# A change to a kernel

A Trainium2 kernel in raw Bass. Each change is traced through the code before it is run; then its result is given, and at the end why.

## The inputs

The reference program's inputs, by name, type and shape:

~~~text
L0_attn_a_hidden_states: float32 [8, 512, 128]
L0_attn_a_q_w: float32 [128, 128]
L0_attn_a_k_w: float32 [128, 128]
L0_attn_a_v_w: float32 [128, 128]
L0_attn_a_b_w: float32 [4, 128]
L0_attn_a_q_cw: float32 [128, 4]
L0_attn_a_k_cw: float32 [128, 4]
L0_attn_a_v_cw: float32 [128, 4]
L0_attn_a_fir_short_w: float32 [4, 32, 5]
L0_attn_a_fir_long_w: float32 [4, 32, 64]
L0_attn_a_mlp1_w: float32 [128, 144]
L0_attn_a_mlp1_b: float32 [128]
L0_attn_a_mlp2_w: float32 [4, 128]
L0_attn_a_mlp2_b: float32 [4]
L0_attn_a_logit_temp: float32 [1]
L0_attn_a_conv_res_logit: float32 [4]
L0_attn_a_norm_w: float32 [32]
L0_attn_a_o_w: float32 [128, 128]
L0_attn_b_WQ: float32 [128, 128]
L0_attn_b_WK: float32 [128, 128]
L0_attn_b_WV: float32 [128, 128]
L0_attn_b_WO: float32 [128, 128]
L0_ffn_w_router: float32 [128, 32]
L0_ffn_w_gate: float32 [32, 128, 128]
L0_ffn_w_up: float32 [32, 128, 128]
L0_ffn_w_down: float32 [32, 128, 128]
~~~

## The kernel

This version passes the check below. Parts that the changes do not touch are left out, as marked.

~~~python
from contextlib import ExitStack
import numpy as np
import concourse.bass as bass
from concourse import mybir
F32 = mybir.dt.float32
BF16 = mybir.dt.bfloat16
I32 = mybir.dt.int32
ALU = mybir.AluOpType
ACT = mybir.ActivationFunctionType
AX = mybir.AxisListType
P = 128
B, L, D = 8, 512, 128
T = B * L
NT = T // P
TB = L // P
H, DK = 4, 32
C = 32
G = T // C
GB = L // C
TAPS = 4
PROB_FLOOR = 0.02
KL = 64
LN_EPS = 1e-5
RING = 4
class Jobs:
    def __init__(self):
        self.n = 0
        self.named = {}
    def next(self, *name):
        i = self.n
        self.n += 1
        if name:
            self.named[name] = i
        return i
    def done(self, *name):
        return self.named[name] + 1
def rows(dram, cols):
    return dram.rearrange("(t p) d -> p t d", p=P)
def attn_a(nc, sems, s_x, x_in, x_out, w, cst):
    NTR = 8
    ctx = ExitStack()
    with ctx:
        R = ctx.enter_context(nc.sbuf_tensor("a_regions", [P, 11, 4096], F32))
        xnT = ctx.enter_context(nc.sbuf_tensor("a_xnT", [P, B, L + TAPS - 1], F32))
        def reg(i, n=1):
            return R[:, i:i + n, :].rearrange("p a b -> p (a b)")
        small = lambda name, shape, dt=F32: ctx.enter_context(nc.sbuf_tensor("a_" + name, shape, dt))
        ident = small("ident", [P, P])
# ... lines 49 to 53 left out
        bk = small("bk", [P, 2, G])
        wo = small("wo", [P, P])
        masks = small("masks", [P, 3, C])
        wbig = small("wbig", [P, 3, P])
        hdr = small("hdr", [P, 16])
        X = reg(9).rearrange("p (t d) -> p t d", t=NT)
        xn = reg(10).rearrange("p (t d) -> p t d", t=NT)
        stats6 = reg(6)[:, 0:NT * 6].rearrange("p (t s) -> p t s", s=6)
        WC = reg(8)[:, 0:12 * P].rearrange("p (s j c) -> p s j c", s=3, j=TAPS)
        CWB = reg(7)[:, 12 * P:24 * P].rearrange("p (s j c) -> p s j c", s=3, j=TAPS)
        WQKV = reg(7)[:, 24 * P:27 * P].rearrange("p (s c) -> p s c", s=3)
        bwT = reg(7)[:, 27 * P:27 * P + H]
        VT = reg(3)
        VH = reg(4).rearrange("p (g d) -> p g d", d=DK)
        vE = reg(5).rearrange("p (t c) -> p t c", c=P)
        vO = reg(6).rearrange("p (t c) -> p t c", c=P)
        FT = reg(1, 2).rearrange("p (r t c) -> p r t c", r=2, t=NT)
        TR = reg(9, 2).rearrange("p (r c f m) -> p r c f m", r=NTR, c=8, f=2)
        LS = reg(9).rearrange("p (g d) -> p g d", d=DK)
        LLG = reg(10).rearrange("p (g d) -> p g d", d=DK)
        KQ = reg(1, 2).rearrange("p (g s c) -> p g s c", s=2, c=C)
        VK = reg(5, 2).rearrange("p (g s c) -> p g s c", s=2, c=C)
        AK = reg(7, 2).rearrange("p (g s c) -> p g s c", s=2, c=C)
        MS = reg(3).rearrange("p (g c) -> p g c", c=C)
        ME = reg(0).rearrange("p (h r c) -> p h r c", h=H, r=C)
        TI = reg(3).rearrange("p (r h c) -> p h r c", h=H, r=C)
        TIr = reg(3).rearrange("p (r n) -> p r n", r=C)
        TMP = reg(5).rearrange("p (h n) -> p h n", h=H)
        TT = reg(0).rearrange("p (g c) -> p g c", c=C)
        AT = reg(3).rearrange("p (g c) -> p g c", c=C)
        SS = reg(0).rearrange("p (g c) -> p g c", c=C)
        DH = reg(3).rearrange("p (g c) -> p g c", c=C)
        QKH = reg(6).rearrange("p (i s g c) -> p i s g c", i=4, s=2, c=C)
        w1s = small("w1s", [P, H, P])
        w2p = small("w2p", [P, DK])
        NW = 8 + 3 + 2 * H + 1 + H
        XS = [LS, LLG, DH, VH]
        SQX = [AK[:, :, 1, :], VK[:, :, 1, :], AK[:, :, 1, :], AK[:, :, 1, :]]
        ST = KQ[:, :, 0, :]
        STT = VK[:, :, 1, :]
        H1 = [reg(0)[:, i * L:(i + 1) * L] for i in range(8)]
        LG = reg(2).rearrange("p (g s) -> p g s", s=DK)
        OH = reg(1).rearrange("p (g d) -> p g d", d=DK)
        O2 = reg(7).rearrange("p (g d) -> p g d", d=DK)
        OSQ = LLG
        OT = reg(9)
        OSCR = reg(7)[:, 3584:4096]
        groups = ((0, 4), (4, 6), (6, 8))
        XR = xnT[:, :, :].rearrange("p b l -> p (b l)")[:, 0:T].rearrange("p (t d) -> p t d", d=D)
# ... lines 103 to 105 left out
        PR = sm[:, 0:512].rearrange("p (g k) -> p g k", k=4)
        R1, R2 = sm[:, 512:512 + G], sm[:, 640:640 + G]
        O3 = sm[:, 1024:1536].rearrange("p (g d) -> p g d", d=DK)
        w1x, bw, flip = (wbig[:, i, :] for i in range(3))
        banks_a = [ctx.enter_context(nc.psum_tensor(f"a_pa{i}", [P, 512], F32)) for i in range(RING)]
        banks_v = [ctx.enter_context(nc.psum_tensor(f"a_pv{i}", [P, 512], F32)) for i in range(RING)]
        sem = lambda name: sems.enter_context(nc.semaphore("a_" + name))
        pe_a, pe_v = sem("pe_a"), sem("pe_v")
        act_job, dve_job = sem("act_job"), sem("dve_job")
        s_w, s_out = sem("s_w"), sem("s_out")
        s_t = [sem(f"s_t{i}") for i in range(NTR)]
        s_pad, s_bw, s_wc, s_ln, s_sd, s_rs = (sem(n) for n in ("pad", "bw", "wc", "ln", "sd", "rs"))
        s_vo, s_voz, s_sq, s_nrm, s_kh, s_dve, s_pool, s_beta, s_vk, s_msb, s_el, s_elp, s_tz = (
            sem(n) for n in ("vo", "voz", "sq", "nrm", "kh", "dve", "pool", "beta", "vk", "msb", "el", "elp", "tz"))
        s_beta0, s_beta1, s_scan, s_kt, s_ss, s_rd, s_bk, s_r2 = (sem(n) for n in ("beta0", "beta1", "scan", "kt", "ss", "rd", "bk", "r2"))
        s_st, s_sqx, s_l2, s_stt, s_hdr2, s_e, s_ex, s_mix, s_ms, s_rms, s_o, s_oT, s_w1s, s_elim, s_bst, s_p, s_pl, s_o2 = (
            sem(n) for n in ("st", "sqx", "l2", "stt", "hdr2", "e", "ex", "mix", "ms", "rms", "o", "oT", "w1s", "elim", "bst", "p", "pl", "o2"))
        JA, JV = Jobs(), Jobs()
        NSLAB = P // 8
        block = ctx.enter_context(nc.Block())
        def eliminate(eng, hs, chain, last):
            n = hs.stop - hs.start
            eng.wait_ge(act_job, JA.done("me", C // 4 - 1))
            eng.wait_ge(s_tz, 1)
            for j in range(C - 1):
                r, c = C - 1 - j, j + 1
                tmp = TMP[:, hs, 0:r * c].rearrange("p h (r c) -> p h r c", c=c)
                if j:
                    eng.wait_ge(chain, 2 * j)
                eng.tensor_tensor(tmp, ME[:, hs, j + 1:C, j:j + 1].to_broadcast([P, n, r, c]),
                                  TI[:, hs, j:j + 1, 0:c].to_broadcast([P, n, r, c]), ALU.mult).then_inc(chain, 1)
                eng.wait_ge(chain, 2 * j + 1)
                ins = eng.tensor_tensor(TI[:, hs, j + 1:C, 0:c], TI[:, hs, j + 1:C, 0:c], tmp, ALU.add)
                if j < C - 2:
                    ins.then_inc(chain, 1)
            ins.then_inc(last, 1)
        def gate_pe(pe, bank_a, bank_v):
            def logits(b):
                bank = bank_v("lg", b)
                pe.wait_ge(act_job, JA.done("h1", b, H - 1))
                for h in range(H):
                    mm = pe.matmul(bank[DK * h:DK * h + DK, :], w2p[:, :], H1[(b * H + h) % 8], start=True, stop=True)
                mm.then_inc(pe_v, 1)
            for b in range(B):
                for h in range(H):
# ... lines 151 to 153 left out
                    pe.matmul(bank[:, :], w1x, xnT[:, b, TAPS - 1:], start=True, stop=False)
                    pe.matmul(bank[:, :], w1s[:, h, :], STT[:, b * GB:(b + 1) * GB, :], start=False, stop=True).then_inc(pe_a, 1)
                if b:
                    logits(b - 1)
            logits(B - 1)
            for b in range(B):
                bank = bank_v("o", b)
                pe.wait_ge(s_oT, b + 1)
                for j in range(TB):
                    t = b * TB + j
                    mm = pe.matmul(bank[:, j * P:(j + 1) * P], OT[:, t * P:(t + 1) * P], wo[:, :], start=True, stop=True)
                mm.then_inc(pe_v, 1)
        def gate_act(act, bank, copy):
            act.wait_ge(act_job, JA.done("ku", B - 1))
            act.wait_ge(pe_a, JA.done("ku", B - 1))
            act.activation(SQX[0], XS[0], ACT.Square).then_inc(s_sqx, 1)
            act.wait_ge(pe_v, JV.done("qa", G // 8 - 1))
            act.activation(SQX[1], XS[1], ACT.Square).then_inc(s_sqx, 1)
            act.wait_ge(s_r2, 1)
# ... lines 173 to 189 left out
            def exps(n):
                b0, b1 = groups[n]
                gs = slice(b0 * GB, b1 * GB)
                act.wait_ge(s_e, n + 1)
                act.activation(PR[:, gs, :], PR[:, gs, :], ACT.Exp, scale=hdr[:, 10:11]).then_inc(s_ex, 1)
            def squares(n):
                b0, b1 = groups[n]
                for b in range(b0, b1):
                    gs = slice(b * GB, b * GB + GB)
                    act.wait_ge(s_mix, b + 1)
                    act.activation(OSQ[:, gs, :], OH[:, gs, :], ACT.Square).then_inc(s_o, 1)
                act.wait_ge(s_ms, n + 1)
                act.activation(R1[:, b0 * GB:b1 * GB], R1[:, b0 * GB:b1 * GB], ACT.Sqrt, bias=eps[:, 0:1], scale=1.0 / DK).then_inc(s_rms, 1)
            for b in range(B):
                for h in range(H):
                    if b >= 2 and h == 0:
                        act.wait_ge(pe_v, JV.done("lg", b - 2))
                    act.activation(H1[(b * H + h) % 8], bank("h1", b, h)[:, :], ACT.Gelu_apprx_tanh,
                                   bias=hdr[:, 7:8]).then_inc(act_job, 1)
# ... lines 209 to 215 left out
        def gate_pool(pool):
            pool.wait_ge(dve_job, JV.done("scan", GB - 2))
            pool.memset(ST[:, :, 16:], 0.0).then_inc(s_bst, 1)
            for b in range(B):
# ... lines 220 to 223 left out
                if b:
                    pool.wait_ge(s_o2, b)
                pool.tensor_tensor(O2[:, gs, :], XS[1][:, gs, :], PR[:, gs, 1:2].to_broadcast([P, GB, DK]), ALU.mult).then_inc(s_pl, 1)
                pool.tensor_tensor(O3, XS[3][:, gs, :], PR[:, gs, 3:4].to_broadcast([P, GB, DK]), ALU.mult).then_inc(s_pl, 1)
                pool.wait_ge(s_pl, 2 * b + 2)
                pool.tensor_tensor(O2[:, gs, :], O2[:, gs, :], O3, ALU.add).then_inc(s_o2, 1)
        @block.tensor
        def _(pe):
            def bank_a(*name):
                i = JA.next(*name)
                if i >= RING:
                    pe.wait_ge(act_job, i - RING + 1)
                return banks_a[i % RING]
            def bank_v(*name):
                i = JV.next(*name)
                if i >= RING:
                    pe.wait_ge(dve_job, i - RING + 1)
                return banks_v[i % RING]
            pe.wait_ge(s_w, 16 * NW)
            for b in range(B):
                bank = bank_a("xnT", b)
                for j in range(TB):
                    pe.wait_ge(s_ln, b * TB + j + 1)
                    mm = pe.transpose(bank[:, j * P:(j + 1) * P], xn[:, b * TB + j, :], ident[:, :])
                mm.then_inc(pe_a, 1)
            pe.wait_ge(s_wc, 2)
            pe.wait_ge(s_pad, 3)
            for b in range(B):
                bank = bank_a("v", b)
                pe.wait_ge(act_job, JA.done("xnT", b))
                for j in range(TAPS):
                    mm = pe.matmul(bank[:, :], WC[:, 2, j, :], xnT[:, b, j:j + L], start=j == 0, stop=j == TAPS - 1)
                mm.then_inc(pe_a, 1)
            pe.wait_ge(s_bw, 1)
            for b in range(B):
                bank = bank_v("beta", b)
                pe.matmul(bank[:, :], bw, xnT[:, b, TAPS - 1:], start=True, stop=True).then_inc(pe_v, 1)
            for b in range(B):
                bank = bank_a("vE", b)
                pe.wait_ge(act_job, JA.done("v", b))
                for j in range(TB):
                    t = b * TB + j
                    mm = pe.transpose(bank[:, j * P:(j + 1) * P], VT[:, t * P:(t + 1) * P], ident[:, :])
                mm.then_inc(pe_a, 1)
            pe.wait_ge(s_voz, 1)
            pe.wait_ge(s_vo, 32)
            for s in range(NSLAB):
                bank = bank_a("fir", s)
                pe.wait_ge(s_t[s % NTR], 16 * (s // NTR + 1))
                for c in range(8):
                    for half in range(2):
                        mm = pe.matmul(bank[:, (2 * c + half) * NT:(2 * c + half + 1) * NT],
                                       TR[:, s % NTR, c, :, :].rearrange("p f m -> p (f m)"), (vO, vE)[half][:, :, 8 * s + c],
                                       start=True, stop=True)
                mm.then_inc(pe_a, 1)
            pe.wait_ge(act_job, JA.done("fir", NSLAB - 1))
            for k in range(2 * B):
                bank = bank_v("firT", k)
                for j in range(4):
                    mm = pe.transpose(bank[:, j * P:(j + 1) * P], FT[:, j % 2, 2 * k + j // 2, :], flip)
                mm.then_inc(pe_v, 1)
            for b in range(B):
                for s in range(2):
                    bank = bank_a("kq", s, b)
# ... lines 288 to 290 left out
            for q in range(G // 8):
                bank = bank_v("kk", q)
                pe.wait_ge(act_job, JA.done("kq", 1, q // 2))
                for g in range(8 * q, 8 * q + 8):
                    for h in range(H):
                        e = slice(DK * h, DK * h + DK)
                        mm = pe.matmul(bank[e, (g % 8) * 64:(g % 8) * 64 + 64], KQ[e, g, 0, :],
                                       KQ[e, g, :, :].rearrange("p s c -> p (s c)"), start=True, stop=True)
                mm.then_inc(pe_v, 1)
            pe.wait_ge(s_msb, B)
            for q in range(C // 4):
# ... lines 302 to 322 left out
            for q in range(G // 8):
                pe.wait_ge(act_job, JA.done("uw", q))
                bank = bank_v("qa", q)
                for g in range(8 * q, 8 * q + 8):
                    for h in range(H):
                        e = slice(DK * h, DK * h + DK)
                        mm = pe.matmul(bank[e, (g % 8) * 64:(g % 8) * 64 + 64], VK[e, g, 1, :],
                                       AK[e, g, :, :].rearrange("p s c -> p (s c)"), start=True, stop=True)
                mm.then_inc(pe_v, 1)
                if q % 2 == 1:
                    bank = bank_a("ku", q // 2)
# ... lines 334 to 340 left out
            for i in range(1, GB - 1):
# ... lines 342 to 346 left out
                for b in range(B):
                    for h in range(H):
                        e = slice(DK * h, DK * h + DK)
                        mm = pe.matmul(bank[e, b * C:(b + 1) * C], AT[e, b * GB + i, :], SS[e, b * GB + i, :],
                                       start=True, stop=True)
                mm.then_inc(pe_v, 1)
            pe.wait_ge(dve_job, JV.done("scan", GB - 2))
            for b in range(B):
                bank = bank_v("dh", b)
                for i in range(GB):
                    g = b * GB + i
                    for h in range(H):
# ... lines 359 to 362 left out
                        mm = pe.matmul(o, AK[e, g, 0, :], VK[e, g, 0, :], start=i == 0, stop=True)
                mm.then_inc(pe_v, 1)
            gate_pe(pe, bank_a, bank_v)
        @block.sync
        def _(sp):
            xr = rows(x_in, D)
            for i in range(B):
                sp.dma_start(X[:, i * TB:(i + 1) * TB, :], xr[:, i * TB:(i + 1) * TB, :]).then_inc(s_x[i], 16)
            sp.dma_start(ident[:, :], cst["ident"]).then_inc(s_w, 16)
            sp.dma_start(flip, cst["flip"]).then_inc(s_w, 16)
            sp.dma_start(masks[:, :, :], cst["masks"]).then_inc(s_w, 16)
            sp.dma_start(WQKV, w["qkvT"]).then_inc(s_w, 16)
            sp.dma_start(CWB.rearrange("p s j c -> p (s j c)"),
                         bass.AP(tensor=w["cw"].tensor, offset=0, ap=[[0, P], [1, 12 * P]])).then_inc(s_w, 16)
            sp.dma_start(bwT, w["bT"]).then_inc(s_w, 16)
            sp.dma_start(w1x, w["w1xT"]).then_inc(s_w, 16)
            sp.dma_start(wo[:, :], w["oT"]).then_inc(s_w, 16)
            sp.dma_start(w2p[:, 0:4], w["w2T"]).then_inc(s_w, 16)
            sp.dma_start(hdr[:, 0:4], bass.AP(tensor=w["b2"].tensor, offset=0, ap=[[0, P], [1, 4]])).then_inc(s_w, 16)
            sp.dma_start(hdr[:, 4:5], bass.AP(tensor=w["temp"].tensor, offset=0, ap=[[0, P], [1, 1]])).then_inc(s_w, 16)
            for h in range(H):
                e = slice(DK * h, DK * h + DK)
                sp.dma_start(hdr[e, 5:6], bass.AP(tensor=w["res"].tensor, offset=h, ap=[[0, DK], [1, 1]])).then_inc(s_w, 16)
                sp.dma_start(hdr[e, 6:7], w["norm"]).then_inc(s_w, 16)
            sp.dma_start(hdr[:, 7:8], w["b1"]).then_inc(s_w, 16)
            sp.wait_ge(s_w1s, 1)
            for h in range(H):
                sp.dma_start(w1s[DK * h:DK * h + 16, h, :], w["w1sT"]).then_inc(s_w, 16)
            for s in range(NSLAB):
                if s == 0:
                    sp.wait_ge(s_ln, NT)
                elif s == NTR // 2:
                    sp.wait_ge(pe_a, JA.done("xnT", B - 1))
                elif s >= NTR:
                    sp.wait_ge(pe_a, JA.done("fir", s - NTR))
                src = bass.AP(tensor=w["fir"].tensor, offset=8 * s * 2 * 192,
                              ap=[[1, P], [192, 16], [1, 64]])
                sp.dma_start(TR[:, s % NTR, :, :, :].rearrange("p c f m -> p (c f) m"), src).then_inc(s_t[s % NTR], 16)
            sp.wait_ge(pe_v, JV.done("lg", B - 1))
            for b in range(B):
                sp.dma_start(XR[:, b * TB:(b + 1) * TB, :], xr[:, b * TB:(b + 1) * TB, :]).then_inc(s_x[b], 16)
# ... lines 404 to 409 left out
        def _(pool):
# ... lines 411 to 414 left out
            pool.memset(w1s[:, :, :], 0.0).then_inc(s_w1s, 1)
            pool.memset(xnT[:, :, 0:TAPS - 1], 0.0).then_inc(s_pad, 2)
            pool.wait_ge(s_w, 16 * NW)
            for s in range(3):
                for j in range(TAPS):
                    ins = pool.tensor_tensor(WC[:, s, j, :], WQKV[:, s, :], CWB[:, s, j, :], ALU.mult)
            ins.then_inc(s_wc, 2)
            pool.wait_ge(s_sd, 1)
            pool.memset(vO[0:64, :, :].rearrange("p (b j) c -> p b j c", j=TB)[:, :, 0, :], 0.0).then_inc(s_voz, 1)
            pool.wait_ge(act_job, JA.done("vE", B - 1))
            pool.dma_start(vO[64:128, :, :], vE[0:64, :, :]).then_inc(s_vo, 16)
            pool.dma_start(vO[0:64, :, :].rearrange("p (b j) c -> p b j c", j=TB)[:, :, 1:, :],
                           vE[64:128, :, :].rearrange("p (b j) c -> p b j c", j=TB)[:, :, 0:TB - 1, :]).then_inc(s_vo, 16)
            pool.wait_ge(s_bk, 1)
            for b in range(B):
                gs = slice(b * GB, b * GB + GB)
# ... lines 431 to 444 left out
        def _(act):
            jobs = Jobs()
            def bank(name, *rest):
                i = jobs.next()
                assert JA.named[(name, *rest)] == i, (name, rest)
                act.wait_ge(pe_a, i + 1)
                return banks_a[i % RING]
            def copy(out, in_):
                return act.activation(out, in_, ACT.Copy)
            act.wait_ge(s_pad, 3)
            act.wait_ge(s_sd, 1)
            act.activation(rstd[:, :], mv[:, :, 1], ACT.Sqrt, bias=eps[:, 0:1]).then_inc(s_rs, 1)
            for b in range(B):
                copy(xnT[:, b, TAPS - 1:], bank("xnT", b)[:, :]).then_inc(act_job, 1)
            for b in range(B):
                act.activation(VT[:, b * L:(b + 1) * L], bank("v", b)[:, :], ACT.Silu).then_inc(act_job, 1)
            for b in range(B):
                copy(vE[:, b * TB:(b + 1) * TB, :].rearrange("p t c -> p (t c)"), bank("vE", b)[:, :]).then_inc(act_job, 1)
            for s in range(NSLAB):
                src = bank("fir", s)[:, :].rearrange("p (c r t) -> p c r t", c=8, r=2)
                for half in range(2):
                    ins = copy(FT[:, half, :, 8 * s:8 * s + 8].rearrange("p t c -> p c t"), src[:, :, half, :])
                ins.then_inc(act_job, 1)
            act.wait_ge(s_beta0, 1)
            act.activation(beta[:, :], beta[:, :], ACT.Sigmoid).then_inc(s_beta1, 1)
            act.wait_ge(pe_v, JV.done("firT", 2 * B - 1))
            for b in range(B + 1):
                if b < B:
                    for s in range(2):
# ... lines 474 to 486 left out
            def ku(b):
                copy(KQ[:, b * GB:(b + 1) * GB, 0, :], bank("ku", b)[:, :].rearrange("p (g c) -> p g c", c=C)).then_inc(act_job, 1)
            for q in range(G // 8):
                copy(VK[:, 8 * q:8 * q + 8, :, :].rearrange("p g s c -> p (g s c)"), bank("uw", q)[:, :]).then_inc(act_job, 1)
            for b in range(B):
                ku(b)
            gate_act(act, bank, copy)
        @block.vector
        def _(dve):
            jobs = Jobs()
            link_n = [0]
            def link(ins):
                link_n[0] += 1
                ins.then_inc(s_dve, 1)
                dve.wait_ge(s_dve, link_n[0])
            def bank(name, *rest):
                i = jobs.next()
                assert JV.named[(name, *rest)] == i, (name, rest)
                dve.wait_ge(pe_v, i + 1)
                return banks_v[i % RING]
            bc = lambda ap, n=GB: ap.to_broadcast([P, n, C])
# ... lines 508 to 517 left out
            for t in range(NT):
                dve.tensor_scalar(xn[:, t, :], X[:, t, :], mv[:, t, 0:1], rstd[:, t:t + 1], ALU.subtract, ALU.mult).then_inc(s_ln, 1)
            dve.wait_ge(s_w, 16 * NW)
            dve.tensor_copy(bw.rearrange("p (h r) -> p h r", h=H), bwT.to_broadcast([P, H, DK])).then_inc(s_bw, 1)
            for b in range(B):
                if b:
# ... lines 524 to 530 left out
                dve.transpose(VH[:, b * GB:(b + 1) * GB, :].rearrange("p g d -> p (g d)"), VT[:, b * L:(b + 1) * L])
            dve.wait_ge(s_beta1, 1)
            dve.tensor_scalar(beta[:, :], beta[:, :], 1e-6, None, ALU.max).then_inc(s_beta, 1)
            for k in range(2 * B):
                src = bank("firT", k)[:, :].rearrange("p (r f m) -> p r f m", r=4, f=2)
                for f in range(2):
                    ins = dve.transpose((LLG, LS)[f][:, 8 * k:8 * k + 8, :].rearrange("p (r i) d -> p r (i d)", i=2), src[:, :, f, :])
                ins.then_inc(dve_job, 1)
            for b in range(B + 1):
                gs = slice(b * GB, b * GB + GB)
                if b < B:
# ... lines 542 to 561 left out
            for q in range(G // 8):
                gs = slice(8 * q, 8 * q + 8)
                kk = bank("kk", q)[:, :].rearrange("p (g s c) -> p g s c", g=8, s=2)
                dve.tensor_tensor(MS[:, gs, :], kk[:, :, 0, :], masks[:, 0:1, :].to_broadcast([P, 8, C]), ALU.mult)
                dve.tensor_tensor(AK[:, gs, 0, :], kk[:, :, 1, :], masks[:, 1:2, :].to_broadcast([P, 8, C]), ALU.mult).then_inc(dve_job, 1)
            dve.wait_ge(pe_a, JA.done("me", C // 4 - 1))
            link(dve.memset(reg(3), 0.0))
# ... lines 569 to 572 left out
            for q in range(G // 8):
                gs = slice(8 * q, 8 * q + 8)
                qa = bank("qa", q)[:, :].rearrange("p (g s c) -> p g s c", g=8, s=2)
                dve.tensor_tensor(KQ[:, gs, 1, :], KQ[:, gs, 1, :], qa[:, :, 0, :], ALU.subtract)
                dve.tensor_tensor(AT[:, gs, :], masks[:, 2:3, :].to_broadcast([P, 8, C]), qa[:, :, 1, :], ALU.subtract).then_inc(dve_job, 1)
                if q == 0:
                    dve.wait_ge(dve_job, JV.done("kk", G // 8 - 1))
# ... lines 580 to 678 left out
E_ = 32
F = 128
CAP = -(-T * 5 // (4 * E_))
SLOTS = E_ * CAP
CH = 4
CT = CH * CAP // P
def moe(nc, sems, s_x, x0, x_in, x_out, w, cst, xbuf, ybuf, tag, first):
    ctx = ExitStack()
    with ctx:
        sb = lambda name, shape, dt=F32: ctx.enter_context(nc.sbuf_tensor(f"{tag}_{name}", shape, dt))
        sem = lambda name: sems.enter_context(nc.semaphore(f"{tag}_{name}"))
        X, XT = sb("X", [P, NT, D]), sb("XT", [P, NT, D])
        tr = sb("tr", [P, SLOTS])
        wg, wu, wd = (sb(n, [P, E_, F]) for n in ("wg", "wu", "wd"))
        BR = sb("BR", [P, SLOTS // P, D])
        YA, YB = sb("YA", [P, E_, D]), sb("YB", [CAP - P, E_, D])
        GY = BR[:, 0:NT, :]
        wr, ident, eps = sb("wr", [P, E_]), sb("ident", [P, P]), sb("eps", [P, 1])
# ... lines 697 to 700 left out
        LG, EX = sb("LG", [P, NT, E_]), sb("EX", [P, NT, E_])
        OH, PO = sb("OH", [P, NT, E_], BF16), sb("PO", [P, NT, E_], BF16)
# ... lines 703 to 707 left out
        banks_a = [ctx.enter_context(nc.psum_tensor(f"{tag}_pa{i}", [P, 512], F32)) for i in range(RING)]
        banks_v = [ctx.enter_context(nc.psum_tensor(f"{tag}_pv{i}", [P, 512], F32)) for i in range(RING)]
        pe_a, pe_v, act_job, dve_job = (sem(n) for n in ("pe_a", "pe_v", "act_job", "dve_job"))
        s_gy = [sem(f"gy{b}") for b in range(B)]
        s_c, s_w, s_z, s_zf, s_sd, s_rs, s_ln, s_dve, s_bf, s_lg, s_ex, s_oh, s_idx, s_sc, s_sg, s_y, s_xs, s_out = (
            sem(n) for n in ("c", "w", "z", "zf", "sd", "rs", "ln", "dve", "bf", "lg", "ex", "oh", "idx", "sc", "sg", "y", "xs", "out"))
        JA, JV = Jobs(), Jobs()
# ... lines 715 to 717 left out
            def bank_a(*name):
                i = JA.next(*name)
                if i >= RING:
                    pe.wait_ge(act_job, i - RING + 1)
                return banks_a[i % RING]
            def bank_v(*name):
                i = JV.next(*name)
                if i >= RING:
                    pe.wait_ge(dve_job, i - RING + 1)
                return banks_v[i % RING]
# ... lines 728 to 749 left out
            def down(e):
                if e % 2 == 0:
                    down.bank = bank_a("y", e // 2)
                o = (e % 2) * 2 * D
                pe.wait_ge(dve_job, JV.done("gu", e))
                pe.matmul(down.bank[:, o:o + D], hT[:, e % 4, 0:P], wd[:, e, :], start=True, stop=True)
                mm = pe.matmul(down.bank[0:CAP - P, o + D:o + 2 * D], hT[:, e % 4, P:CAP], wd[:, e, :], start=True, stop=True)
                if e % 2:
                    mm.then_inc(pe_a, 1)
            def turn(c):
                pe.wait_ge(s_x[c], x0 + 32)
                for k in range(0, CT, 4):
                    bank = bank_a("bt", c, k)
                    for j in range(k, min(k + 4, CT)):
                        mm = pe.transpose(bank[:, (j - k) * P:(j - k + 1) * P], BR[:, CT * c + j, :], ident[:, :])
                    mm.then_inc(pe_a, 1)
# ... lines 766 to 828 left out
            def bank(name, *rest):
                i = jobs.next()
                assert JA.named[(name, *rest)] == i, (name, rest)
                act.wait_ge(pe_a, i + 1)
                return banks_a[i % RING]
            def copy(out, in_):
                return act.activation(out, in_, ACT.Copy)
# ... lines 836 to 842 left out
            def turn(c):
                for k in range(0, CT, 4):
                    n = min(4, CT - k) * P
                    if c == 0 and k == 0:
                        act.wait_ge(pe_v, JV.done("lg", 1))
                    copy(tr[:, (c * CT + k) * P:(c * CT + k) * P + n], bank("bt", c, k)[:, 0:n]).then_inc(act_job, 1)
            def y(q):
                src = bank("y", q)[:, :].rearrange("p (e s d) -> p e s d", e=2, s=2)
                copy(YA[:, 2 * q:2 * q + 2, :], src[:, :, 0, :])
                copy(YB[:, 2 * q:2 * q + 2, :], src[0:CAP - P, :, 1, :]).then_inc(act_job, 1)
# ... lines 853 to 867 left out
            def link(ins):
                link_n[0] += 1
                ins.then_inc(s_dve, 1)
                dve.wait_ge(s_dve, link_n[0])
            def bank(name, *rest):
                i = jobs.next()
                assert JV.named[(name, *rest)] == i, (name, rest)
                dve.wait_ge(pe_v, i + 1)
                return banks_v[i % RING]
# ... lines 877 to 941 left out
HB, DB = 16, D // 16
CLAMP = 1e5
Q_PART = (0, 0, 1, 1, 0, 2)
K_PART = (0, 1, 0, 1, 2, 0)
NTERM = len(Q_PART)
MAXROW = NTERM * DB
SEC = (0, 512, 896, 1152)
PW = 1280
def attn_b(nc, sems, s_x, x0, x_in, x_out, w, cst, stack):
    ctx = ExitStack()
    with ctx:
        sb = lambda name, shape, dt=F32: ctx.enter_context(nc.sbuf_tensor(f"b_{name}", shape, dt))
        sem = lambda name: sems.enter_context(nc.semaphore(f"b_{name}"))
        X = sb("X", [P, NT, D])
        xn, xnT = sb("xn", [P, 2 * TB, D]), sb("xnT", [P, 2, L])
        wp = sb("wp", [P, 5, D])
        rope = sb("rope", [P, 4, L])
        WO = sb("WO", [P, D])
        ident, eps = sb("ident", [P, P]), sb("eps", [P, 1])
        identb, mqf, mq, mk = sb("identb", [P, P], BF16), sb("mqf", [P, 2, P]), sb("mq", [P, P], BF16), sb("mk", [P, P], BF16)
        mv, stats6, rstd = sb("mv", [P, NT, 2]), sb("stats6", [P, NT, 6]), sb("rstd", [P, NT])
        RT = sb("RT", [P, 2, 2, L])
        PS = sb("PS", [P, 2, 2, 3, L], BF16)
        QS, KS = sb("QS", [P, 2, HB, L], BF16), sb("KS", [P, 2, HB, L], BF16)
        zr = sb("zr", [3, L], BF16)
        VX = sb("VX", [P, 3, TB, HB, 32])
        PB = sb("PB", [P, 8, PW])
        MX, MR = sb("MX", [P, TB, HB]), sb("MR", [P, TB, HB])
        N3 = sb("N3", [P, TB, 3, HB], BF16)
        NMT = sb("NMT", [3 * HB, L], BF16)
        OT, RC, OTK, OTT = sb("OT", [P, 2, L]), sb("RC", [P, TB, 4]), sb("OTK", [P, TB, D]), sb("OTT", [P, L])
        banks_a = [ctx.enter_context(nc.psum_tensor(f"b_pa{i}", [P, 512], F32)) for i in range(RING)]
        banks_v = [ctx.enter_context(nc.psum_tensor(f"b_pv{i}", [P, 512], F32)) for i in range(RING)]
        pe_a, pe_v, act_job, dve_job = (sem(n) for n in ("pe_a", "pe_v", "act_job", "dve_job"))
        (s_c, s_set, s_cb, s_sd, s_rs, s_ln, s_dve, s_pool, s_ps, s_nm, s_cp, s_cd, s_qz, s_vx, s_out) = (
            sem(n) for n in ("c", "set", "cb", "sd", "rs", "ln", "dve", "pool", "ps", "nm", "cp", "cd", "qz", "vx", "out"))
# ... lines 978 to 980 left out
        JA, JV = Jobs(), Jobs()
        NC = 5
        LOADS = 16 * (2 * NTERM + 1)
# ... lines 984 to 1007 left out
        def load(sp, b):
            s = b % 2
            sp.wait_ge(s_st[s], 32 * (b // 2 + 1))
            sp.wait_ge(s_set, 3)
            sp.wait_ge(s_qz, 1)
            if b >= 2:
                sp.wait_ge(pe_a, JA.done("sc", b - 2, HB - 1, 2))
            for t in range(NTERM):
                e = slice(DB * t, DB * t + DB)
                for k, (S, part) in enumerate(((QS, Q_PART), (KS, K_PART))):
                    sp.dma_start(S[e, s, :, :], stack[s, k, part[t]].rearrange("(h d) t -> d h t", d=DB)).then_inc(s_ld[s], 16)
            sp.dma_start(QS[MAXROW:MAXROW + 3, s, :, :], zr[:, None, :].to_broadcast([3, HB, L])).then_inc(s_ld[s], 16)
# ... lines 1020 to 1022 left out
            def bank_a(*name):
                i = JA.next(*name)
                if i >= RING:
                    pe.wait_ge(act_job, i - RING + 1)
                return banks_a[i % RING]
            def bank_v(*name):
                i = JV.next(*name)
                if i >= RING:
                    pe.wait_ge(dve_job, i - RING + 1)
                return banks_v[i % RING]
# ... lines 1033 to 1153 left out
            def link(ins):
                link_n[0] += 1
                ins.then_inc(s_pool, 1)
                pool.wait_ge(s_pool, link_n[0])
            def clamp(n):
                b, h = n // HB, n % HB
                pool.wait_ge(act_job, JA.done("sc", b, h, 0))
                e = PB[:, h % 8, 0:512]
                pool.tensor_scalar(e, e, 1.0, None, ALU.min).then_inc(s_cp, 1)
# ... lines 1163 to 1180 left out
        def _(act):
            jobs = Jobs()
            def bank(name, *rest):
                i = jobs.next()
                assert JA.named[(name, *rest)] == i, (name, rest)
                act.wait_ge(pe_a, i + 1)
                return banks_a[i % RING]
            def copy(out, in_):
                return act.activation(out, in_, ACT.Copy)
# ... lines 1190 to 1193 left out
            for step, b, i in steps():
# ... lines 1195 to 1218 left out
                elif step == "out":
                    if b:
                        act.wait_ge(pe_v, JV.done("out", b - 1))
                    copy(OTT[:, :], bank("oT", b)[:, :]).then_inc(act_job, 1)
        @block.vector
        def _(dve):
            jobs = Jobs()
            link_n = [0]
            def link(ins):
                link_n[0] += 1
                ins.then_inc(s_dve, 1)
                dve.wait_ge(s_dve, link_n[0])
            def bank(name, *rest):
                i = jobs.next()
                assert JV.named[(name, *rest)] == i, (name, rest)
                dve.wait_ge(pe_v, i + 1)
                return banks_v[i % RING]
            def clamp(n):
                b, h = n // HB, n % HB
                dve.wait_ge(act_job, JA.done("sc", b, h, 2))
                e = PB[:, h % 8, 512:PW]
                dve.tensor_scalar(e, e, 1.0, None, ALU.min).then_inc(s_cd, 1)
# ... lines 1241 to 1252 left out
            for step, b, i in steps():
                s = b % 2
                if step == "project":
                    if b >= 2:
                        dve.wait_ge(pe_a, JA.done("xT", b - 2))
                    for t in range(b * TB, b * TB + TB):
                        dve.tensor_scalar(xn[:, t % (2 * TB), :], X[:, t, :], mv[:, t, 0:1], rstd[:, t:t + 1],
                                          ALU.subtract, ALU.mult).then_inc(s_ln, 1)
                    if b:
                        dve.wait_ge(s_ps, 2 * b)
# ... lines 1263 to 1283 left out
                elif step == "norm":
# ... lines 1285 to 1290 left out
                    dve.tensor_tensor(OTK[:, :, 4 * DB * i:4 * DB * (i + 1)].rearrange("p t (j d) -> p t j d", j=4),
                                      src[:, :, :, 0:DB], RC[:, :, :].to_broadcast([P, TB, 4, DB]), ALU.mult).then_inc(dve_job, 1)
                elif step == "out":
                    xb = X[:, b * TB:(b + 1) * TB, :].rearrange("p t d -> p (t d)")
                    dve.tensor_tensor(xb, xb, bank("out", b)[:, :], ALU.add).then_inc(dve_job, 1)
def layers(nc, x_in, x_out, wa, wb, wf, ca, cb, cf):
    x1, x2, x3 = (nc.dram_tensor(f"x{i}", [T, D], F32).ap() for i in (1, 2, 3))
    xbuf = nc.dram_tensor("xbuf", [SLOTS + T, D], F32).ap()
    ybuf = nc.dram_tensor("ybuf", [SLOTS + 1, D], F32).ap()
    stack = nc.dram_tensor("stack", [2, 2, 3, P, L], BF16).ap()
    with ExitStack() as sems:
        s_x = [sems.enter_context(nc.semaphore(f"batch{b}")) for b in range(B)]
        attn_a(nc, sems, s_x, x_in, x1, wa, ca)
        moe(nc, sems, s_x, 32, x1, x2, wf, cf, xbuf, ybuf, "f1", True)
        attn_b(nc, sems, s_x, 64, x2, x3, wb, cb, stack)
        moe(nc, sems, s_x, 80, x3, x_out, wf, cf, xbuf, ybuf, "f2", False)
def kernel(**inputs):
# ... lines 1308 to 1310 left out
    a = {n[len("L0_attn_a_"):]: np.asarray(v) for n, v in inputs.items() if n.startswith("L0_attn_a_")}
    b = {n[len("L0_attn_b_"):]: np.asarray(v) for n, v in inputs.items() if n.startswith("L0_attn_b_")}
    f = {n[len("L0_ffn_w_"):]: np.asarray(v) for n, v in inputs.items() if n.startswith("L0_ffn_w_")}
    fir = np.zeros((P, 2, 3 * KL), np.float32)
    fir[:, 0, KL:2 * KL] = a["fir_long_w"].reshape(P, KL)
    fir[:, 1, 2 * KL - 5:2 * KL] = a["fir_short_w"].reshape(P, 5)
    swap = np.arange(D) ^ 1
    weights = {
        "a": {"qkvT": np.stack([a["q_w"].T, a["k_w"].T, a["v_w"].T], axis=1),
# ... lines 1320 to 1333 left out
    later = np.where(q > p, -1e30, 0.0)
    ident = p == q
    constants = {
        "a": {"ident": ident, "flip": q == 64 * (p // 64) + 63 - p % 64,
              "masks": np.stack([-1.0 * (r > c), 1.0 * (c >= r), 1.0 * (c == r)], axis=1)},
        "b": {"ident": ident, "causal": np.stack([later, later.T], axis=1),
              "rope": np.stack([cos / np.sqrt(DB), sin / np.sqrt(DB), cos, sin], axis=1)},
        "f": {"ident": ident, "tri": p <= q, "rank": np.tile(np.arange(E_, 0, -1), (P, 1)),
# ... lines 1342 to 1345 left out
    def given(name, array):
        arrays[name] = np.ascontiguousarray(array)
        return nc.dram_tensor(name, array.shape, mybir.dt.from_np(array.dtype), kind="ExternalInput").ap()
    x_ap = given("in_x_dram", x)
    w = {k: {n: given(f"in_{k}_{n}_dram", v) for n, v in d.items()} for k, d in weights.items()}
    cst = {k: {n: given(f"const_{k}_{n}_dram", v.astype(np.float32)) for n, v in d.items()} for k, d in constants.items()}
    out = nc.dram_tensor("out_0_dram", (T, D), F32, kind="ExternalOutput").ap()
# ... lines 1353 to 1356 left out
~~~

## The check

Each version is built for the chip and then run in the instruction-level simulator with its race detector on. The run must end, and the outputs must be finite and agree with the reference within bounds. A version can fail by a data race, a semaphore race, a deadlock, NaN or inf, wrong values, a read of memory that it has not written, or a refusal by the build. The simulator fills memory that was never written with NaN and refuses most reads of bytes that still belong to an earlier tile. The race detector takes semaphore waits and drains, with what follows from them, as order. Queue order serves between TensorE's matmuls and transposes, except in the row-tile case below; on another engine it does not order a compute instruction's write after an earlier compute instruction's read, whatever the distance. It also counts as data races, when nothing orders them, two engines on one PSUM bank and 32-partition quadrant, reads included; two matmuls from different row tiles of one tiling mode into one bank and quadrant; and two Pool instructions in which different Q7 cores both read or both write the same 16 partitions, the cores being counted from each operand's start partition. A wait on an engine's compute instruction covers its earlier compute instructions. Most reads of SBUF or PSUM bytes last written under another tensor's name are refused, padding included.

## Change 1, to the kernel above

~~~diff
--- before.py
+++ after.py
@@ -37,7 +37,7 @@
 def rows(dram, cols):
     return dram.rearrange("(t p) d -> p t d", p=P)
 def attn_a(nc, sems, s_x, x_in, x_out, w, cst):
-    NTR = 8
+    NTR = 4
     ctx = ExitStack()
     with ctx:
         R = ctx.enter_context(nc.sbuf_tensor("a_regions", [P, 11, 4096], F32))
@@ -54,7 +54,7 @@
         bk = small("bk", [P, 2, G])
         wo = small("wo", [P, P])
         masks = small("masks", [P, 3, C])
-        wbig = small("wbig", [P, 3, P])
+        wbig = small("wbig", [P, 2, P])
         hdr = small("hdr", [P, 16])
         X = reg(9).rearrange("p (t d) -> p t d", t=NT)
         xn = reg(10).rearrange("p (t d) -> p t d", t=NT)
@@ -67,8 +67,7 @@
         VH = reg(4).rearrange("p (g d) -> p g d", d=DK)
         vE = reg(5).rearrange("p (t c) -> p t c", c=P)
         vO = reg(6).rearrange("p (t c) -> p t c", c=P)
-        FT = reg(1, 2).rearrange("p (r t c) -> p r t c", r=2, t=NT)
-        TR = reg(9, 2).rearrange("p (r c f m) -> p r c f m", r=NTR, c=8, f=2)
+        TR = reg(1, 2).rearrange("p (r h d n) -> p r h d n", r=NTR, h=H, d=4)
         LS = reg(9).rearrange("p (g d) -> p g d", d=DK)
         LLG = reg(10).rearrange("p (g d) -> p g d", d=DK)
         KQ = reg(1, 2).rearrange("p (g s c) -> p g s c", s=2, c=C)
@@ -86,7 +85,7 @@
         QKH = reg(6).rearrange("p (i s g c) -> p i s g c", i=4, s=2, c=C)
         w1s = small("w1s", [P, H, P])
         w2p = small("w2p", [P, DK])
-        NW = 8 + 3 + 2 * H + 1 + H
+        NW = 7 + 3 + 2 * H + 1 + H
         XS = [LS, LLG, DH, VH]
         SQX = [AK[:, :, 1, :], VK[:, :, 1, :], AK[:, :, 1, :], AK[:, :, 1, :]]
         ST = KQ[:, :, 0, :]
@@ -106,7 +105,7 @@
         PR = sm[:, 0:512].rearrange("p (g k) -> p g k", k=4)
         R1, R2 = sm[:, 512:512 + G], sm[:, 640:640 + G]
         O3 = sm[:, 1024:1536].rearrange("p (g d) -> p g d", d=DK)
-        w1x, bw, flip = (wbig[:, i, :] for i in range(3))
+        w1x, bw = (wbig[:, i, :] for i in range(2))
         banks_a = [ctx.enter_context(nc.psum_tensor(f"a_pa{i}", [P, 512], F32)) for i in range(RING)]
         banks_v = [ctx.enter_context(nc.psum_tensor(f"a_pv{i}", [P, 512], F32)) for i in range(RING)]
         sem = lambda name: sems.enter_context(nc.semaphore("a_" + name))
@@ -121,7 +120,7 @@
         s_st, s_sqx, s_l2, s_stt, s_hdr2, s_e, s_ex, s_mix, s_ms, s_rms, s_o, s_oT, s_w1s, s_elim, s_bst, s_p, s_pl, s_o2 = (
             sem(n) for n in ("st", "sqx", "l2", "stt", "hdr2", "e", "ex", "mix", "ms", "rms", "o", "oT", "w1s", "elim", "bst", "p", "pl", "o2"))
         JA, JV = Jobs(), Jobs()
-        NSLAB = P // 8
+        NSLAB = DK // 4
         block = ctx.enter_context(nc.Block())
         def eliminate(eng, hs, chain, last):
             n = hs.stop - hs.start
@@ -268,20 +267,15 @@
             pe.wait_ge(s_voz, 1)
             pe.wait_ge(s_vo, 32)
             for s in range(NSLAB):
-                bank = bank_a("fir", s)
                 pe.wait_ge(s_t[s % NTR], 16 * (s // NTR + 1))
-                for c in range(8):
-                    for half in range(2):
-                        mm = pe.matmul(bank[:, (2 * c + half) * NT:(2 * c + half + 1) * NT],
-                                       TR[:, s % NTR, c, :, :].rearrange("p f m -> p (f m)"), (vO, vE)[half][:, :, 8 * s + c],
-                                       start=True, stop=True)
-                mm.then_inc(pe_a, 1)
-            pe.wait_ge(act_job, JA.done("fir", NSLAB - 1))
-            for k in range(2 * B):
-                bank = bank_v("firT", k)
-                for j in range(4):
-                    mm = pe.transpose(bank[:, j * P:(j + 1) * P], FT[:, j % 2, 2 * k + j // 2, :], flip)
-                mm.then_inc(pe_v, 1)
+                for half in range(2):
+                    bank = bank_v("fir", s, half)
+                    for d in range(4):
+                        for h in range(H):
+                            mm = pe.matmul(bank[DK * h:DK * h + DK, d * P:(d + 1) * P],
+                                           (vO, vE)[half][:, :, DK * h + 4 * s + d], TR[:, s % NTR, h, d, :],
+                                           start=True, stop=True)
+                    mm.then_inc(pe_v, 1)
             for b in range(B):
                 for s in range(2):
                     bank = bank_a("kq", s, b)
@@ -369,7 +363,6 @@
             for i in range(B):
                 sp.dma_start(X[:, i * TB:(i + 1) * TB, :], xr[:, i * TB:(i + 1) * TB, :]).then_inc(s_x[i], 16)
             sp.dma_start(ident[:, :], cst["ident"]).then_inc(s_w, 16)
-            sp.dma_start(flip, cst["flip"]).then_inc(s_w, 16)
             sp.dma_start(masks[:, :, :], cst["masks"]).then_inc(s_w, 16)
             sp.dma_start(WQKV, w["qkvT"]).then_inc(s_w, 16)
             sp.dma_start(CWB.rearrange("p s j c -> p (s j c)"),
@@ -389,15 +382,11 @@
             for h in range(H):
                 sp.dma_start(w1s[DK * h:DK * h + 16, h, :], w["w1sT"]).then_inc(s_w, 16)
             for s in range(NSLAB):
-                if s == 0:
-                    sp.wait_ge(s_ln, NT)
-                elif s == NTR // 2:
-                    sp.wait_ge(pe_a, JA.done("xnT", B - 1))
-                elif s >= NTR:
-                    sp.wait_ge(pe_a, JA.done("fir", s - NTR))
-                src = bass.AP(tensor=w["fir"].tensor, offset=8 * s * 2 * 192,
-                              ap=[[1, P], [192, 16], [1, 64]])
-                sp.dma_start(TR[:, s % NTR, :, :, :].rearrange("p c f m -> p (c f) m"), src).then_inc(s_t[s % NTR], 16)
+                if s >= NTR:
+                    sp.wait_ge(pe_v, JV.done("fir", s - NTR, 1))
+                src = bass.AP(tensor=w["fir"].tensor, offset=16 * s * 2 * 192 + P - 1,
+                              ap=[[-1, P], [192, 32], [1, 64]])
+                sp.dma_start(TR[:, s % NTR].rearrange("p h d (f m) -> p (h d f) m", f=2), src).then_inc(s_t[s % NTR], 16)
             sp.wait_ge(pe_v, JV.done("lg", B - 1))
             for b in range(B):
                 sp.dma_start(XR[:, b * TB:(b + 1) * TB, :], xr[:, b * TB:(b + 1) * TB, :]).then_inc(s_x[b], 16)
@@ -460,14 +449,9 @@
                 act.activation(VT[:, b * L:(b + 1) * L], bank("v", b)[:, :], ACT.Silu).then_inc(act_job, 1)
             for b in range(B):
                 copy(vE[:, b * TB:(b + 1) * TB, :].rearrange("p t c -> p (t c)"), bank("vE", b)[:, :]).then_inc(act_job, 1)
-            for s in range(NSLAB):
-                src = bank("fir", s)[:, :].rearrange("p (c r t) -> p c r t", c=8, r=2)
-                for half in range(2):
-                    ins = copy(FT[:, half, :, 8 * s:8 * s + 8].rearrange("p t c -> p c t"), src[:, :, half, :])
-                ins.then_inc(act_job, 1)
             act.wait_ge(s_beta0, 1)
             act.activation(beta[:, :], beta[:, :], ACT.Sigmoid).then_inc(s_beta1, 1)
-            act.wait_ge(pe_v, JV.done("firT", 2 * B - 1))
+            act.wait_ge(pe_v, JV.done("fir", NSLAB - 1, 1))
             for b in range(B + 1):
                 if b < B:
                     for s in range(2):
@@ -531,11 +515,14 @@
                 dve.transpose(VH[:, b * GB:(b + 1) * GB, :].rearrange("p g d -> p (g d)"), VT[:, b * L:(b + 1) * L])
             dve.wait_ge(s_beta1, 1)
             dve.tensor_scalar(beta[:, :], beta[:, :], 1e-6, None, ALU.max).then_inc(s_beta, 1)
-            for k in range(2 * B):
-                src = bank("firT", k)[:, :].rearrange("p (r f m) -> p r f m", r=4, f=2)
-                for f in range(2):
-                    ins = dve.transpose((LLG, LS)[f][:, 8 * k:8 * k + 8, :].rearrange("p (r i) d -> p r (i d)", i=2), src[:, :, f, :])
-                ins.then_inc(dve_job, 1)
+            dve.wait_ge(pe_a, JA.done("xnT", B - 1))
+            for s in range(NSLAB):
+                for half in range(2):
+                    src = bank("fir", s, half)[:, :].rearrange("p (d f m) -> p d f m", d=4, f=2)
+                    for f in range(2):
+                        dst = (LLG, LS)[f].rearrange("p (t r i) d -> p r d i t", r=2, i=2)
+                        ins = dve.transpose(dst[:, half, 4 * s:4 * s + 4], src[:, :, f, :])
+                    ins.then_inc(dve_job, 1)
             for b in range(B + 1):
                 gs = slice(b * GB, b * GB + GB)
                 if b < B:
@@ -1311,9 +1298,10 @@
     a = {n[len("L0_attn_a_"):]: np.asarray(v) for n, v in inputs.items() if n.startswith("L0_attn_a_")}
     b = {n[len("L0_attn_b_"):]: np.asarray(v) for n, v in inputs.items() if n.startswith("L0_attn_b_")}
     f = {n[len("L0_ffn_w_"):]: np.asarray(v) for n, v in inputs.items() if n.startswith("L0_ffn_w_")}
-    fir = np.zeros((P, 2, 3 * KL), np.float32)
-    fir[:, 0, KL:2 * KL] = a["fir_long_w"].reshape(P, KL)
-    fir[:, 1, 2 * KL - 5:2 * KL] = a["fir_short_w"].reshape(P, 5)
+    fir = np.zeros((H, DK // 4, 4, 2, 3 * KL), np.float32)
+    fir[..., 0, KL - 1:2 * KL - 1] = a["fir_long_w"].reshape(H, DK // 4, 4, KL)[..., ::-1]
+    fir[..., 1, KL - 1:KL + 4] = a["fir_short_w"].reshape(H, DK // 4, 4, 5)[..., ::-1]
+    fir = fir.transpose(1, 0, 2, 3, 4).reshape(P, 2, 3 * KL)
     swap = np.arange(D) ^ 1
     weights = {
         "a": {"qkvT": np.stack([a["q_w"].T, a["k_w"].T, a["v_w"].T], axis=1),
@@ -1334,8 +1322,7 @@
     later = np.where(q > p, -1e30, 0.0)
     ident = p == q
     constants = {
-        "a": {"ident": ident, "flip": q == 64 * (p // 64) + 63 - p % 64,
-              "masks": np.stack([-1.0 * (r > c), 1.0 * (c >= r), 1.0 * (c == r)], axis=1)},
+        "a": {"ident": ident, "masks": np.stack([-1.0 * (r > c), 1.0 * (c >= r), 1.0 * (c == r)], axis=1)},
         "b": {"ident": ident, "causal": np.stack([later, later.T], axis=1),
               "rope": np.stack([cos / np.sqrt(DB), sin / np.sqrt(DB), cos, sin], axis=1)},
         "f": {"ident": ident, "tri": p <= q, "rank": np.tile(np.arange(E_, 0, -1), (P, 1)),
~~~

### Trace

1. Hunks in order.
 - `NTR` 8→4: four `s_t` semaphores and four TR slots.
 - `wbig` 3→2 planes.
 - `FT` removed; `TR` moves from regions 9 and 10 to 1 and 2, viewed as (r h d n).
 - `NW` loses 1, and the name `flip` goes.
 - `NSLAB` 16→8.
 - PE: the fir matmuls take vO/vE as stationary operand and TR as moving operand, write banks_v, and the flip transposes go.
 - SP: the flip load goes; the TR loads get a new source pattern and waits.
 - ACT: the fir copies go and a pe_v wait changes.
 - DVE: new transposes into LLG/LS, plus a pe_a wait.
 - Host: new fir table, no flip constant.

2. Counts for `s_w`. The remaining loads are ident, masks, WQKV, CWB, bwT, w1x, wo, w2p (8), hdr b2 and temp (2), res and norm (2·4), b1 (1), w1s (4). The sum is 23, and `NW = 7 + 3 + 8 + 1 + 4` is 23. The waits on 16·NW are reachable and still mean every load.

3. TR size. One slot is 4·4·128 = 2048 fp32; four slots are 8192, exactly two 4096-element regions. Does anything live in regions 1 and 2 when SP writes them with no wait for s = 0..3? The printed early views include X (9), xn (10), stats6 (6), WC (8), CWB/WQKV/bwT (7), VT (3), VH (4), vE (5), vO (6). KQ, LG and OH are later. Free at that time.

4. TR reuse. At s=4 SP waits `JV.done("fir", 0, 1)`. The beta jobs are JV 0..7, so ("fir",0,1) is job 9 and the wait is pe_v ≥ 10, raised by the last matmul reading slot 0. At s=7 it is ("fir",3,1), job 15, pe_v ≥ 16. PE at s=4 waits `s_t[0]` ≥ 32; only one load per semaphore is in flight, since the second follows PE's use of the first. No semaphore race here.

5. The load pattern. Offset 16·s·2·192 + 127 = 6144·s + 127; source (p, row, m) is element 127 − p + m of row, so 0 to 190 inside a 192-element row. Rows per slab: 4·4·2 = 32 = 6144/192. At s=7 the end lies at 43008 + 31·192 + 190 = 49150, below 49152. The destination `"p h d (f m) -> p (h d f) m"` is [128, 32, 64], matching the source. The partition step of −1 is on the DRAM side, where no partition rule applies; the Trainium skill does not say that a DMA refuses a negative DRAM step. Each run is 64 elements; 4096 runs over 16 engines stays far under 65,535.

6. Filter values. Channel DK·h + 4s + d is `reshape(H, 8, 4, …)` index [h][s][d], then transposed to s, h, d, f: this agrees with TR. Long row: index 63 + lag holds w[63 − lag]. Matmul output m sums v[p]·fir[127 − p + m], so lag = 64 + m − p, the distance from token 64 + m back to p. The old table with flip gave tap p − m − 1 = 63 − lag: identical. Short: index 63 + lag holds w5[4 − lag] for lag 0..4, as before (old 123 + j with j = 4 − lag). vO is shifted by 64, so half 0 gives tokens 0..63 of the tile and half 1 gives 64..127.

7. Matmul shapes. Stationary `(vO, vE)[half][:, :, DK*h+4*s+d]` is [128, 32], moving is [128, 128], output is 32 partitions × 128 columns at partition 32h. d=3 ends at column 512, one bank. K is 128 throughout, so every matmul spans all rows and no two row tiles share a bank; the four h values are column tiles on separate quadrants. Repeated `start=True` in one quadrant clears bits but leaves data (the Trainium skill's PSUM page), and no group accumulates, so columns from earlier d survive. `logits` already uses K=128 with 32-partition outputs.

8. Banks. Fir jobs are JV 8..23, 16 jobs as firT had. Job 8 waits dve_job ≥ 5, job 23 waits ≥ 20. DVE drains in the same s, half order and its name assertion holds; the increment is on the second transpose, covering the first. Removing 16 JA jobs puts kq at 24 on both PE and ACT, as both fir loops go.

9. DVE output layout. src is [128, d=4, m=64], partitions 32h + t. The stream is eight 32-wide blocks in (d, i) order. A 32×32 transpose gives partition 32h + m%32, column t. dst `"(t r i) d -> p r d i t"` at half, 4s..4s+3 is [128, 4, 2, 32]: 256 elements in the same (d, i, t) order, address (4t + 2·half + i)·32 + 4s + d. At s=7, half=1, d=3, i=1, t=31 it is 127·32 + 31 = 4095, the last element. Chunk 4t + 2r + i in sequence and dk in the channel slot match VH's layout.

10. The shapes given to that transpose differ: [128,4,64] in, [128,4,2,32] out. Is this refused? Element counts agree and each block is a whole 32-run; output has partition plus three free dimensions. Whether the builder compares the dimension lists is not printed, so this remains a residual risk rather than a finding.

11. Overwriting regions 9 and 10. LLG covers xn, read by the PE transposes; `dve.wait_ge(pe_a, JA.done("xnT", B - 1))` orders it. LS covers X, read by DVE's own `tensor_scalar`, where queue order would not serve. Those increment s_ln, PE waits up to s_ln ≥ 32 in the last xnT job, and that job's pe_a is what DVE awaits. The read-to-write order therefore exists through semaphores, also for DVE's older statistics reads.

12. Removed waits. PE's wait on act_job "fir" goes; its reads of vE (ACT) and vO are ordered by `s_vo ≥ 32`, whose DMAs followed act_job vE, and by s_voz. ACT's KQ copies overwrite TR only after pe_v ≥ JV.done("fir",7,1) = 24, when every TR read has ended; the TR loads precede those matmuls. The same wait protects vE and vO in regions 5 and 6. SP's dropped s_ln and xnT waits guarded regions TR no longer uses.

13. Cycle search. DVE needs s_beta1 before fir; ACT's sigmoid needs s_beta0, which comes from beta work ahead of fir. PE then needs s_vo, from Pool after ACT's vE copies, which need only PE's earlier vE jobs. SP's s ≥ 4 loads need only fir of s − 4. No cycle in the printed lines. Left-out lines 431–444, 474–486 and 542–561 may name old jobs; that is not guessed.

14. Weighing: arithmetic, banks and ordering all close. The riskiest new access is DVE's write of LS over X, closed by the pe_a xnT wait through s_ln. Remaining doubt sits with the transpose's unequal dimension lists and the −1 DMA step, both build matters. The forecast is a pass.

Verdict before the run: it passes the check (chance of passing: 77 in 100).

### Result

The version was refused by the build.

~~~text
ValueError: I-4542: neuron-cc cannot compile the DMA traced at kernel.py:389. Its source access pattern on in_a_fir_dram is [[-1, 128], [192, 32], [1, 64]] ([step, count] in elements, after Bass reshaped it to match the other side), starting at element 127. Dim 0 has a step of -1, and only a later dim may step backwards through DRAM. Issue one DMA for each step of dim 0, or copy in forward order and reorder afterwards (a matmul with a flipped identity reverses the partitions of finite values).
  line 1341, in kernel: got = _run(nc, [arrays], core_ids=[0])
~~~

## Trying a fix

The build refuses the `TR` load on SP: its source on `in_a_fir_dram` is `[[-1, 128], [192, 32], [1, 64]]`, starting at element 127, and dim 0 may not step backwards. Change 1 brought this in with `offset=16 * s * 2 * 192 + P - 1` and `ap=[[-1, P], [192, 32], [1, 64]]`; element 127 is the offset at s = 0. The replaced load used `[1, P]`. For the matmuls as they stand, partition p must still receive elements 127 - p to 190 - p of each of 32 rows, in ascending m. One repair is to give those values under a positive dim 0 step. Reversing m instead would take single-element runs, and one DMA per partition would take 128 for each slab. The host already builds `fir`, so laying out one 64-element window per partition there keeps matmuls, slots and semaphore counts unchanged.

~~~diff
--- before.py
+++ after.py
@@ -385,6 +385,6 @@
                 if s >= NTR:
                     sp.wait_ge(pe_v, JV.done("fir", s - NTR, 1))
-                src = bass.AP(tensor=w["fir"].tensor, offset=16 * s * 2 * 192 + P - 1,
-                              ap=[[-1, P], [192, 32], [1, 64]])
+                src = bass.AP(tensor=w["fir"].tensor, offset=s * P * 32 * KL,
+                              ap=[[32 * KL, P], [KL, 32], [1, KL]])
                 sp.dma_start(TR[:, s % NTR].rearrange("p h d (f m) -> p (h d f) m", f=2), src).then_inc(s_t[s % NTR], 16)
             sp.wait_ge(pe_v, JV.done("lg", B - 1))
@@ -1302,5 +1302,6 @@
     fir[..., 0, KL - 1:2 * KL - 1] = a["fir_long_w"].reshape(H, DK // 4, 4, KL)[..., ::-1]
     fir[..., 1, KL - 1:KL + 4] = a["fir_short_w"].reshape(H, DK // 4, 4, 5)[..., ::-1]
-    fir = fir.transpose(1, 0, 2, 3, 4).reshape(P, 2, 3 * KL)
+    fir = fir.transpose(1, 0, 2, 3, 4).reshape(DK // 4, 32, 3 * KL)
+    fir = np.stack([fir[:, :, P - 1 - i:P - 1 - i + KL] for i in range(P)], axis=1)
     swap = np.arange(D) ^ 1
     weights = {
~~~

The table becomes [8, 128, 32, 64]; partition i of a slab holds elements 127 - i to 190 - i of each row, exactly what the backward step fetched. All source steps are now positive, and s = 7 ends at 8 · 262144, the table's end. DRAM use grows to 8 MiB; SBUF and semaphores do not change. The left-out weights entry likely passes `fir` unchanged. A fault in the new transposes or in region reuse could still show, but the trace's orderings support a pass. Chance of passing: 82 in 100.

The patched version passed the check.

The patched version passed, so the build accepts the positive-step source and the values agree with the reference; it was not run on a chip. The patch cures the fault for the check and keeps the change, with `flip` and `FT` still gone. It gives up the compact table: 49152 elements become 2097152. That `fir` goes unchanged through the left-out weights entry was a guess, marked as likely. No other printed load steps backwards.

## Why change 1 failed

The deciding rule comes from the build's message: the outermost dim of a DMA's DRAM source may not step backwards, while a later dim may. Staying in bounds does not help: every address the load names lies inside its row of the table. Before the change, the `fir` load stepped forwards in all three dims, and the reversal was done on PE with `flip`.

On a chip. The build refuses this version, so no program exists and nothing reaches a chip.

The trace in hindsight. Step 5 had the fault in hand. It noted "The partition step of −1 is on the DRAM side, where no partition rule applies" and went on to descriptor counts, so it took the absence of a known rule as permission. The arithmetic there is right; the legality of the step was left unchecked. Step 14 names the step as remaining doubt but still forecasts a pass.

The printed code gave a hint: the kernel before the change reads its `fir` table with `[[1, P], [192, 16], [1, 64]]`. Removing `flip` in favour of a -1 step brings in a new kind of operand, and no other printed `bass.AP` has a negative step.

Step 10's doubt about the transpose with unequal dimension lists did not come true: the patched version keeps those lines and passes.

To carry over. When a change moves a reversal from compute into a DMA, check the sign of the step in each dim of the DRAM pattern: the build refuses a negative step in dim 0. Not knowing a rule against such a new operand leaves its legality open, so weigh it in the forecast.
